# Batched attention over condition tokens with edge-label bias and residual addition

A Trainium2 kernel in raw Bass, and a series of changes to it. Each change is traced through the code, then its result is given.

The kernel walks over the batches in unrolled Python loops, one instruction stream per engine: sync moves data, TensorE multiplies into the PSUM tensors `gen`, `aff` and `tp`, and ScalarE, VectorE and GpSimd do the elementwise work. Float32 operands of the large products are split into a high and a low part, and three products are summed. Per batch, row sums become flags in `nzc`, go through `nz_dram`, and return broadcast in `nz`, which `add_query` uses to add the query term to the self features. Key products for a group of batches pass through `aff` into `gh` and `gl`; scores use `aff` as well, and attention sums use `gen` and `tp`, or `aff` in the last batch. All ordering between engines comes from counting semaphores, and the next batch's work is interleaved with the current one.

## The inputs

The reference program's inputs, by name, type and shape:

~~~text
x: float32 [16, 512, 512]
cond_1024: float32 [16, 512]
mask_BxSxSx11_ik0: int32 [16, 512, 512, 11]
L0_cond_W_self: float32 [512, 1024]
L0_cond_b_self: float32 [512]
L0_cond_w_bias: float32 [11]
L0_cond_b_bias: float32 []
L0_cond_Wq: float32 [2, 512, 512]
L0_cond_bq: float32 [2, 512]
L0_cond_Wk: float32 [2, 512, 512]
L0_cond_bk: float32 [2, 512]
L0_cond_Wout: float32 [2, 16, 32, 512]
L0_cond_bout: float32 [2, 512]
~~~

## The kernel

This version passes the check below. Parts that the changes do not touch are left out, as marked.

~~~python
from contextlib import ExitStack
import concourse.bass as bass
import numpy as np
from concourse import mybir
F32 = mybir.dt.float32
F32R = mybir.dt.float32r
I32 = mybir.dt.int32
ALU = mybir.AluOpType
ACT = mybir.ActivationFunctionType
AX_X = mybir.AxisListType.X
P = 128
F = 512
FC = F // P
N = 512
T = N // P
M = 20
L = 11
H = 16
DH = F // H
D = 2
H4 = P // DH
HG = H // H4
GD = HG * D
BLK = H4 * M
S = GD * BLK
SH = S // 2
QG = HG * H4
MA = 16
MR = M - MA
WC = HG + 1
XL = 2
FL = 1
G2 = HG // 2
GU = FC * G2
LG = 3
GB = 3
VD = 2 * H4 * D
NEG = -9000000000000000.0
SCALE = 1.0 / np.sqrt(DH)
def build(nc, B, a, out):
    KV = B * M
    VB_ROWS = (P // M) * M
    v_chunks = [(r, min(VB_ROWS, KV - r)) for r in range(0, KV, VB_ROWS)]
    with ExitStack() as ctx:
        def sb(name, shape, dt=F32, stack=ctx):
            return stack.enter_context(nc.sbuf_tensor(name, shape, dt))
        def sem(name):
            return ctx.enter_context(nc.semaphore(name))
        gen = ctx.enter_context(nc.psum_tensor("gen", [P, 2, 512], F32))
        aff = ctx.enter_context(nc.psum_tensor("aff", [P, 2, 2, 512], F32))
        tp = ctx.enter_context(nc.psum_tensor("tp", [P, 2, 512], F32))
# ... lines 52 to 120 left out
        zr = sb("zr", [P, T, P])
        sff.append(sb("sff1", [P, FC, N]))
        sff.append(sb("sff2", [P, FC, N]))
        va = sb("va", [P, HG, DH])
        vr = sb("vr", [P, HG, DH])
        kh_dram = nc.dram_tensor("kh_scratch", (P, B * GD * M), F32, kind="Internal").ap()
        c_dram = nc.dram_tensor("c_scratch", (B, S), F32, kind="Internal").ap()
        v_dram = nc.dram_tensor("v_scratch", (H4 * D, B, M, HG * DH), F32, kind="Internal").ap()
        nz_dram = nc.dram_tensor("nz_scratch", (B, N), F32, kind="Internal").ap()
        s_small, s_late, s_q_in, s_w2, s_kvx = sem("small_in"), sem("small_late_in"), sem("q_in"), sem("w2_in"), sem("kvx_in")
        s_w1 = [sem("w1_in0"), sem("w1_in1"), sem("w1_in2"), sem("w1_in3")]
        s_wk = [sem("wk_in0"), sem("wk_in1"), sem("wk_in2"), sem("wk_in3")]
        s_wo, s_wq, s_id = sem("wo_in"), sem("wq_in"), sem("ident_in")
        s_zero, s_w1h, s_w1l, s_kvh, s_kvl = sem("zeroed"), sem("w1_high"), sem("w1_low"), sem("kvx_high"), sem("kvx_low")
        s_wkh, s_wkl, s_woh, s_wol = sem("wk_high"), sem("wk_low"), sem("wo_high"), sem("wo_low")
        s_onesr, s_one, s_q, s_qrow, s_qt, s_qb = (sem("ones_set"), sem("one_set"), sem("q_ready"), sem("q_rows"),
                                                    sem("q_transposed"), sem("qb_done"))
        s_kvs, s_kvq = sem("kv_sums"), sem("kv_query")
        s_sfk, s_sfkf, s_sfkh, s_sfkl = sem("kv_feat"), sem("kv_feat_full"), sem("kv_feat_high"), sem("kv_feat_low")
        s_kp, s_k, s_cp, s_c4 = sem("k_ready"), sem("k_done"), sem("bqk_ready"), sem("bqk_done")
        s_bqp, s_bqd, s_bh, s_bl = sem("bq_with_bself"), sem("bq_blocks"), sem("bqk_high"), sem("bqk_low")
        s_vp, s_vc, s_bo = sem("v_ready"), sem("v_copied"), sem("bout_sum")
        s_cst, s_vst = sem("bqk_stored"), [sem("v_stored0"), sem("v_stored1"), sem("v_stored2")]
        s_xin = sem("x_in")
        s_out = [sem("out_stored0"), sem("out_stored1"), sem("out_stored2")]
        s_kst = [sem("kh_stored0"), sem("kh_stored1")]
        s_mskin, s_khin, s_cin, s_vin = sem("mask_in"), sem("kh_in"), sem("bqk_in"), sem("v_in")
        s_xn0, s_xnin, s_rsum, s_nzc, s_nzst, s_nzin = (sem("rows0_in"), sem("rows_in"), sem("row_sums"), sem("nonzero_rows"), sem("nonzero_stored"),
                                                 sem("nonzero_in"))
        s_xh, s_xl, s_xl1 = sem("x_high_done"), sem("x_low_done"), sem("x_low_done1")
        s_sf, s_sfq, s_sfh, s_sfl, s_sfl2 = (sem("sf_ready"), sem("sf_query_added"), sem("sf_high_done"), sem("sf_low_done"),
                                              sem("sf_low_done2"))
        s_bd = sem("k_blocks_done")
        s_g, s_gh, s_gl = sem("g_ready"), sem("g_high_done"), sem("g_low_done")
        s_aff, s_z, s_mx = sem("scores_ready"), sem("z_done"), sem("max_done")
        s_sub, s_exp, s_sum, s_rcp, s_wr, s_w = (sem("shifted"), sem("exp_done"), sem("sum_done"),
                                           sem("recip_done"), sem("rest_weights_done"), sem("weights_done"))
        s_tp, s_wt, s_wt3 = sem("transposed"), sem("wt_copied"), sem("last_wt_copied")
        s_vr, s_pv, s_u, s_relu, s_ya, s_y = (sem("v_rest_done"), sem("attn_ready"), sem("sum_sf_done"),
                                        sem("relu_done"), sem("x_added"), sem("out_done"))
        s_sub3, s_w3, s_bs, s_y3 = sem("last_shifted"), sem("last_weights_done"), sem("last_bosum_added"), sem("last_out_done")
        s_prod, s_vred, s_cond, s_neg, s_bx = (sem("label_prod"), sem("label_sum"), sem("cond_done"),
                                                     sem("edge_terms_done"), sem("bias_done"))
        starts = [0, *range(2, B, GB)]
        sizes = [e - b for b, e in zip(starts, starts[1:] + [B])]
        def group(b):
            return max(k for k, first in enumerate(starts) if first <= b)
        def next_group(b):
            return starts.index(b + 1) if b + 1 in starts else None
        block = ctx.enter_context(nc.Block())
        SMALL = 3
        LATE = 5
        WARM = 11
        XP = 2
        KEYS = (3, 3, 3, 1)
        def g_part(g, pair, u, r):
            f, k = u // G2, u % G2
            return g[:, 0:sizes[pair], f].rearrange("p b (g r e) -> p r b g e", g=HG, r=2)[:, r, :, 2 * k:2 * k + 2]
        def g_bank(pair, u, r):
            return aff[:, u % G2, r, 0:sizes[pair] * SH // 2].rearrange("p (b g e) -> p b g e", b=sizes[pair], g=2)
        def key_bank(g):
            return (gen if g % 4 < 2 else tp)[:, g % 2, 0:KV]
        def pv_bank(b, h):
            if b == B - 1:
                return aff[:, h // 2, h % 2, :]
            return (gen if h < 2 else tp)[:, h % 2, :]
        def chunk(b, c):
            return b * WC + c
        def wt(b, c):
            return zr[:] if c == 0 else z[b % 2][:, :, (c - 1) * P:c * P]
        LAST_ORDER = (1, 2, 0, 3, 4)
        def last_wt(c):
            k = LAST_ORDER.index(c)
            return (s_wt3, k // 2 + 1) if k % 2 else (s_wt, chunk(B - 1, k // 2 + 1))
        def last_tp(c):
            return chunk(B - 1, LAST_ORDER.index(c) + 1)
        def x_lows(n, c):
            if n == 0:
                return s_xl, c + 1
            if n == 1:
                return (s_xl, FC + c + 1) if c < XP else (s_xl1, c + 1 - XP)
            return (s_xl, FC + XP + (n - 2) * (FC - 1) + c + 1) if c < FC - 1 else (s_xl1, XP + n - 1)
# ... lines 203 to 210 left out
        def batches(body):
            for b in range(B):
                body(b, b % 2, b // 2, min(B - 1 - b, 2))
        @block.sync
        def _(sp):
            def load_x(b):
                sp.dma_start(x[:].rearrange("p c n -> p (c n)"), a["x"][bass.ds(b, 1)].rearrange("o p c n -> p (o c n)")).then_inc(s_xin, 16)
            def load_rows(b, half):
                sp.dma_start(xn[:], a["xn"][bass.ds(b, 1), :, 2 * half:2 * half + 2].rearrange("o p t f -> p (o t) f")).then_inc(s_xnin, 16)
            def store_nonzero(b):
                sp.wait_ge(s_nzc, b + 1)
                sp.dma_start(nz_dram[bass.ds(b, 1)].rearrange("o (p t) -> p (o t)", p=P), nzc[:]).then_inc(s_nzst, 16)
            def load_nonzero(b):
                sp.wait_ge(s_nzst, b * 16 + 16)
                sp.dma_start(nz[:], nz_dram[bass.ds(b, 1)].to_broadcast([P, N])).then_inc(s_nzin, 16)
            def load_mask(b):
                sp.dma_start(msk[:].rearrange("p t d m l -> p t (d m l)"),
                             a["mask"][bass.ds(b, 1)].rearrange("o t p e -> p (o t) e")).then_inc(s_mskin, 16)
            def load_k(pair):
                sp.dma_start(khc[:, 0:sizes[pair]].rearrange("p b g m -> p (b g m)"),
                             kh_dram[:, bass.ds(starts[pair] * GD * M, sizes[pair] * GD * M)]).then_inc(s_khin, 16)
            def load_c(b):
                sp.dma_start(cb[:], c_dram[bass.ds(b, 1)].to_broadcast([P, S])).then_inc(s_cin, 16)
            def load_v(b):
                for q in range(H4 * D):
                    r = q * MA
                    sp.dma_start(va[r:r + MA].rearrange("p j e -> p (j e)"),
                                 v_dram[q, bass.ds(b, 1), 0:MA].rearrange("o m e -> (o m) e")).then_inc(s_vin, 16)
                for q in range(H4 * D):
                    r = q * MR * HG
                    sp.dma_start(vrc[r:r + MR * HG],
                                 v_dram[q, bass.ds(b, 1), MA:M].rearrange("o m (j e) -> (o m j) e", j=HG)).then_inc(s_vin, 16)
            sp.dma_start(w2T, a["w2T"]).then_inc(s_w2, 16)
            sp.dma_start(qT[:], a["qT"]).then_inc(s_q_in, 16)
            sp.dma_start(kvx[:], a["kvx"]).then_inc(s_kvx, 16)
            sp.dma_start(ident[:], a["ident"]).then_inc(s_id, 16)
            for c in range(FC):
                sp.dma_start(w1raw[:, c], a["w1T"][:, c]).then_inc(s_w1[c], 16)
            for dst, src in ((bself, "bself"), (bkc, "bkc"), (bo, "bo")):
                sp.dma_start(dst[:], a[src]).then_inc(s_small, 16)
            for c in range(FC):
                sp.dma_start(wkT[:, c], a["wkT"][:, c]).then_inc(s_wk[c], 16)
            sp.dma_start(woT[:], a["woT"]).then_inc(s_wo, 16)
            load_x(0)
            sp.dma_start(xn0, a["xn"][0]).then_inc(s_xn0, 16)
            sp.dma_start(wq[:], a["wq"]).then_inc(s_wq, 16)
            sp.dma_start(bsrow[:], a["bself_row"].to_broadcast([P, F])).then_inc(s_late, 16)
            for dst, src in ((bqc, "bqc"), (bqd, "heads"), (wb, "wb"), (pmask, "pmask")):
# ... lines 259 to 274 left out
            def store_values(c):
                r, nr = v_chunks[c]
                sp.wait_ge(s_vc, D * (c + 1))
                sp.dma_start(v_rows[r:r + nr], vsb[0:nr, c % 2].rearrange("p h d g e -> p (h d) (g e)")).then_inc(s_vst[c], 16)
            store_values(0)
            sp.wait_ge(s_c4, 1)
            sp.dma_start(c_dram.rearrange("b (g m) -> g b m", g=D * QG), c4[:]).then_inc(s_cst, 16)
            sp.wait_ge(s_rsum, 3)
            load_rows(1, 1)
            sp.wait_ge(s_cst, 16)
            load_c(0)
            store_values(1)
            sp.wait_ge(s_neg, 3)
            load_mask(1)
            store_nonzero(1)
            load_rows(2, 0)
            store_values(2)
            sp.wait_ge(s_sfq, FC)
            load_nonzero(1)
            sp.wait_ge(s_neg, 6)
            load_mask(2)
            for c in range(len(v_chunks)):
                sp.wait_ge(s_vst[c], 16)
            load_v(0)
            def store_out(b):
                sp.wait_ge(s_ya, b * 16 + 16)
                sp.dma_start(out[bass.ds(b, 1)].rearrange("o p c n -> p (o c n)"),
                             sff[b % 3][:].rearrange("p c n -> p (c n)")).then_inc(s_out[b % 3], 16)
            def batch(b, slot, i, ahead):
                if b in starts[:-1]:
# ... lines 305 to 309 left out
                if ahead == 2:
# ... lines 311 to 313 left out
                        sp.wait_ge(*x_lows(1, XP - 1))
                    load_x(b + 2)
                    sp.wait_ge(s_rsum, b * 2 + 5)
                    load_rows(b + 2, 1)
                    if b > 0:
                        sp.wait_ge(s_prod, (b + 2) * LG)
                        load_mask(b + 2)
                if b > 0:
                    store_out(b - 1)
                if ahead == 2:
                    store_nonzero(b + 2)
                    load_rows(b + 3, 0)
                    sp.wait_ge(s_sfq, b * FC + 2 * FC)
                    load_nonzero(b + 2)
                if ahead >= 1:
                    sp.wait_ge(s_pv, b * HG + HG)
                    load_v(b + 1)
                else:
                    for j in (1, 2, 0, 3):
                        if j == 0:
                            sp.wait_ge(s_y, 1)
                        else:
                            sp.wait_ge(s_y3, j)
                        sp.dma_start(out[b, :, j], sff[b % 3][:, j, :]).then_inc(s_out[b % 3], 16)
                    for k in range(3):
                        stored = len(range(k, B, 3))
# ... lines 340 to 342 left out
        def _(pe):
            def ones_product():
                nc.tensor.matmul(tp[:, 0, :].rearrange("p (a b) -> p a b", a=FC), ones_r[:], ones_r[:].unsqueeze(1).to_broadcast([P, FC, P]),
                                 start=True, stop=True)
            def warm():
                pe.wait_ge(s_onesr, 1)
                for _ in range(WARM):
                    ones_product()
            def query():
                pe.wait_ge(s_q_in, 16)
                pe.wait_ge(s_w2, 16)
                for c in range(FC):
                    mm = nc.tensor.matmul(gen[0:B, 0, :], qT[:, c, :], w2T[:, c, :], start=(c == 0), stop=(c == FC - 1))
                mm.then_inc(s_q, 1)
            def query_columns():
                pe.wait_ge(s_id, 16)
                pe.wait_ge(s_qrow, 1)
                for f in range(FC):
                    mm = nc.tensor.transpose(gen[:, 0, f * B:(f + 1) * B], qrow[:, f * P:(f + 1) * P], ident[0:B, 0:B])
                mm.then_inc(s_qt, 1)
# ... lines 363 to 370 left out
                def sums(f, c):
                    cols = slice(f * P, (f + 1) * P)
                    return parts(aff[:, f // 2, f % 2, 0:KV], (w1h[:, c, cols], w1l[:, c, cols]), (kvh[:, c, :], kvl[:, c, :]),
                                 c == 0, c == FC - 1)
# ... lines 375 to 405 left out
            def bias_products():
                pe.wait_ge(s_bqd, 1)
                for g in range(GD):
                    pe.wait_ge(s_bl, g + 1)
                    nc.tensor.matmul(aff[0:D * QG, 0, 0, 0:KV], bqr[:, g, :], bh[:, g, :], start=(g == 0), stop=False)
                    mm = nc.tensor.matmul(aff[0:D * QG, 0, 0, 0:KV], bqr[:, g, :], bl[:, g, :], start=False, stop=(g == GD - 1))
                mm.then_inc(s_cp, 1)
# ... lines 413 to 425 left out
            def parts(acc, lhs, rhs, first, last):
                (lh, ll), (rh, rl) = lhs, rhs
                nc.tensor.matmul(acc, lh, rh, start=first, stop=False)
                nc.tensor.matmul(acc, lh, rl, start=False, stop=False)
                return nc.tensor.matmul(acc, ll, rh, start=False, stop=last)
            def self_feat(n, f, between=None):
                if f >= 2:
                    pe.wait_ge(s_sfq, n * FC + (f - 1))
                elif n >= 2:
                    pe.wait_ge(s_u, (n - 2) * HG + (f + 1))
# ... lines 436 to 445 left out
            def key_products(pair, u, first=False):
# ... lines 447 to 451 left out
                if u >= 2:
                    pe.wait_ge(s_gl, pair * GU + (u - 1))
                for hg in (2 * k, 2 * k + 1):
                    for d in range(D):
# ... lines 456 to 464 left out
                for half in range(2):
                    for f in range(FC):
                        sh, sl = sfh[:, f, t * P:(t + 1) * P], sfl[:, f, t * P:(t + 1) * P]
                        for i, (s, g) in enumerate(((sh, gh), (sh, gl), (sl, gh))):
                            mm = nc.tensor.matmul(aff[:, t % 2, half, 0:SH], s, g[:, b - starts[group(b)], f, half * SH:(half + 1) * SH],
                                                  start=(f == 0 and i == 0), stop=(f == FC - 1 and i == 2))
                    mm.then_inc(s_aff, 1)
            def scores(b, slot, pair, tiles):
                for t in tiles:
                    if b > 0 or t >= 2:
                        pe.wait_ge(s_z, b * T + (t - 1))
                    for f in range(FC):
                        if t == 0 and f == 0:
                            pe.wait_ge(s_gl, pair * GU + GU - 1)
                        elif t == 0 and f == FC - 1:
                            pe.wait_ge(s_gl, pair * GU + GU)
                        if t == 0 and f < FC - FL:
                            pe.wait_ge(s_sfl2, b * (FC - FL) + (f + 1))
                        elif t == 0:
                            pe.wait_ge(s_sfl, b * FL + FL)
                        sh, sl = sfh[:, f, t * P:(t + 1) * P], sfl[:, f, t * P:(t + 1) * P]
                        for i, (s, g) in enumerate(((sh, gh), (sh, gl), (sl, gh))):
                            for half in range(2):
                                mm = nc.tensor.matmul(aff[:, t % 2, half, 0:SH], s, g[:, b - starts[group(b)], f, half * SH:(half + 1) * SH],
                                                      start=(f == 0 and i == 0), stop=(f == FC - 1 and i == 2))
                    mm.then_inc(s_aff, 1)
            def transposes(b, slot, c):
                if c == WC - 1:
                    pe.wait_ge(s_sfq, (b + 1) * FC + FC - 1)
                elif c >= 2:
                    pe.wait_ge(s_wt, chunk(b, c - 1))
# ... lines 496 to 519 left out
            def last_chunk(b, slot):
                pe.wait_ge(*last_wt(1))
                pe.wait_ge(s_w3, 2)
                for t in range(T):
                    src = z[slot if t < T - 1 else 1 - slot]
                    mm = nc.tensor.transpose(wt_bank(b, WC - 1)[:, t * P:(t + 1) * P], src[:, t, (WC - 2) * P:(WC - 1) * P], ident[:])
                mm.then_inc(s_tp, 1)
            def start_sum(b, slot, j):
                pe.wait_ge(s_z, b * T + (T - 1 if j < 2 else T + j - 2))
                pe.wait_ge(s_bs, j + 1)
                nc.tensor.matmul(pv_bank(b, j), ident[:], sff[b % 3][:, j, :], start=True, stop=False)
            def attend_rest(b, slot):
                pe.wait_ge(s_vr, b + 1)
                if b < B - 1:
                    pe.wait_ge(s_wt, chunk(b, WC))
                    pe.wait_ge(s_sfq, (b + 1) * FC + FC)
                else:
                    pe.wait_ge(*last_wt(0))
                for h in range(H4):
                    r = slice(h * DH, (h + 1) * DH)
                    nc.tensor.matmul(pv_bank(b, h), vr[r].rearrange("p j e -> p (j e)"), wt(b, 0)[r], start=(b < B - 1), stop=False)
            def attend(b, chunks):
                if b == B - 1:
                    for j in chunks:
                        pe.wait_ge(*last_wt(j + 1))
                for h in range(H4):
                    r = slice(h * DH, (h + 1) * DH)
                    for j in chunks:
# ... lines 548 to 574 left out
            values(2, 1)
            def batch(b, slot, i, ahead):
                n = b + 1
                pair = next_group(b)
                if ahead == 0:
                    scores(b, slot, group(b), range(1, T - 1))
                    last_scores(b, slot)
                    pe.wait_ge(s_sfq, b * FC + FC)
                    start_sum(b, slot, 0)
                    start_sum(b, slot, 1)
# ... lines 585 to 611 left out
            def x_high(n):
                act.wait_ge(s_xin, n * 16 + 16)
                for c in range(FC):
                    nc.scalar.activation(xh[:, c, :], x[:, c, :], ACT.Copy).then_inc(s_xh, 1)
            def row_sums(n, half, count):
                act.wait_ge(s_xnin, count)
                act.wait_ge(s_nzc, n)
                for t in range(2):
                    last = nc.scalar.activation(xn[:, t, :], xn[:, t, :], ACT.Copy, accum_out=rsum[:, 2 * half + t:2 * half + t + 1])
                last.then_inc(s_rsum, 1)
# ... lines 622 to 628 left out
            def labels(n, some):
                for l in some:
                    last = nc.scalar.activation(prod[:, :, :, l], msk[:, :, :, :, l].rearrange("p t d m -> p t (d m)"), ACT.Copy, scale=wb[:, l:l + 1])
                last.then_inc(s_prod, 1)
            def sf_high(n, slot, f):
                act.wait_ge(s_sfq, n * FC + (f + 1))
                nc.scalar.activation(sfh[:, f, :], sff[n % 3][:, f, :], ACT.Copy).then_inc(s_sfh, 1)
            def k_blocks(pair):
                act.wait_ge(s_khin, pair * 16 + 16)
                for h in range(H4):
                    r = slice(h * DH, (h + 1) * DH)
                    last = nc.scalar.activation(bd[r, :, 0:sizes[pair], h % 2, :], khc[r, 0:sizes[pair]].rearrange("p b g m -> p g b m"), ACT.Copy)
                last.then_inc(s_bd, 1)
            def evict_g(pair, u):
                act.wait_ge(s_g, pair * GU + (u + 1))
                for r in range(2):
                    hi = nc.scalar.activation(g_part(gh, pair, u, r), g_bank(pair, u, r), ACT.Copy)
                hi.then_inc(s_gh, 1)
            def evict_wt(b, c):
                act.wait_ge(s_tp, last_tp(c) if b == B - 1 else chunk(b, c + 1))
                if b == B - 1 and c == LAST_ORDER[0]:
                    act.wait_ge(s_wr, b * T + T)
                nc.scalar.activation(wt(b, c), wt_bank(b, c).rearrange("p (t q) -> p t q", t=T), ACT.Copy).then_inc(s_wt, 1)
            def relu(b, slot, j):
                act.wait_ge(s_u, b * HG + (j + 1))
                nc.scalar.activation(sff[b % 3][:, j, :], sff[b % 3][:, j, :], ACT.Relu, bias=bosum[:, j:j + 1]).then_inc(s_relu, 1)
            def add_bosum(b, slot, j):
                if j == 0:
                    act.wait_ge(s_sfl2, (b + 1) * (FC - FL))
                    act.wait_ge(s_sfl, (b + 1) * FL)
                nc.scalar.activation(sff[b % 3][:, j, :], sff[b % 3][:, j, :], ACT.Identity, bias=bosum[:, j:j + 1]).then_inc(s_bs, 1)
            def last_relu(b, slot, j):
                act.wait_ge(s_pv, b * HG + (j + 1))
                nc.scalar.activation(sff[b % 3][:, j, :], pv_bank(b, j), ACT.Relu).then_inc(s_relu, 1)
# ... lines 663 to 680 left out
            def wk_high(c):
                act.wait_ge(s_wk[c], 16)
                nc.scalar.activation(wkh[:, c], wkT[:, c], ACT.Copy).then_inc(s_wkh, 1)
            def key_feat_high(c):
                act.wait_ge(s_sfkf, c + 1)
                nc.scalar.activation(sfkvh[:, c, :], sfkv[:, c].rearrange("p b m -> p (b m)"), ACT.Identity,
                                     bias=bself[:, c:c + 1]).then_inc(s_sfkh, 1)
# ... lines 688 to 752 left out
            def exponential(b, slot, t):
                act.wait_ge(s_sub, b * T + (t + 1))
                nc.scalar.activation(z[slot][:, t, :], z[slot][:, t, :], ACT.Exp).then_inc(s_exp, 1)
            def next_labels(n, k):
                if k == 0:
                    act.wait_ge(s_mskin, n * 16 + 16)
                    act.wait_ge(s_vred, n * D)
                labels(n, range(k, L, LG))
# ... lines 761 to 826 left out
        def _(dve):
            def row_sums(n, half, src, s_in, count):
                dve.wait_ge(s_in, count)
                nc.vector.tensor_reduce(rsum[:, 2 * half:2 * half + 2], src, AX_X, ALU.add).then_inc(s_rsum, 1)
            def nonzero(n, stored):
                dve.wait_ge(s_rsum, n * 2 + 2)
                if stored:
                    dve.wait_ge(s_nzst, n * 16)
                nc.vector.tensor_scalar(nzc[:], rsum[:], 0.0, None, ALU.not_equal).then_inc(s_nzc, 1)
            def add_query(n, slot, f):
                if f == 0:
                    dve.wait_ge(s_nzin, n * 16 + 16)
                    if n >= 3:
                        dve.wait_ge(s_out[n % 3], n // 3 * 16)
                dve.wait_ge(s_sf, n * FC + (f + 1))
                nc.vector.scalar_tensor_tensor(sff[n % 3][:, f, :], nz[:], qb[:, f, bass.ds(n, 1)], gen[:, f % 2, :],
                                               ALU.mult, ALU.add).then_inc(s_sfq, 1)
            def sf_low(n, slot):
                dve.wait_ge(s_sfh, n * FC + FC)
                nc.vector.tensor_tensor(sfl[:, FC - 1, :], sff[n % 3][:, FC - 1, :], sfh[:, FC - 1, :].bitcast(F32),
                                        ALU.subtract).then_inc(s_sfl, 1)
            def g_low(pair, u):
                dve.wait_ge(s_gh, pair * GU + (u + 1))
                for r in range(2):
                    lo = nc.vector.tensor_tensor(g_part(gl, pair, u, r), g_bank(pair, u, r), g_part(gh, pair, u, r).bitcast(F32), ALU.subtract)
                lo.then_inc(s_gl, 1)
            def last_evict_wt(c):
                dve.wait_ge(s_tp, last_tp(c))
                if c == LAST_ORDER[1]:
                    dve.wait_ge(s_wr, B * T)
                nc.vector.tensor_copy(wt(B - 1, c), wt_bank(B - 1, c).rearrange("p (t q) -> p t q", t=T)).then_inc(s_wt3, 1)
            def last_sub_max(b, slot, t):
                dve.wait_ge(s_mx, b * T + T + 1)
                zt = z[slot][:, t, :].rearrange("p (g m) -> p g m", m=M)
                nc.vector.tensor_tensor(zt, zt, mx[:, t, :].unsqueeze(2).to_broadcast([P, D * QG, M]), ALU.subtract).then_inc(s_sub3, 1)
            def last_normalise(b, slot, t):
                dve.wait_ge(s_rcp, b * T + (t + 1))
                for g in (slice(0, QG), slice(QG, D * QG)):
                    nc.vector.tensor_tensor(z[1 - slot][:, t, 0:HG * P].rearrange("p (g m) -> p g m", m=MA)[:, g],
                                            z[slot][:, t, :].rearrange("p (g m) -> p g m", m=M)[:, g, 0:MA],
                                            rcp[:, t, g].unsqueeze(2).to_broadcast([P, QG, MA]), ALU.mult).then_inc(s_w3, 1)
            def last_out(b, slot, j):
                dve.wait_ge(s_pv, b * HG + (j + 1))
                nc.vector.scalar_tensor_tensor(sff[b % 3][:, j, :], pv_bank(b, j), 0.0, x[:, j, :], ALU.max, ALU.add).then_inc(s_y3, 1)
            def add_sf(b, slot, j):
                dve.wait_ge(s_pv, b * HG + (j + 1))
                nc.vector.tensor_tensor(sff[b % 3][:, j, :], pv_bank(b, j), sff[b % 3][:, j, :], ALU.add).then_inc(s_u, 1)
            def label_sum(n, d):
                if d == 0:
                    dve.wait_ge(s_prod, n * LG + LG)
                    dve.wait_ge(s_neg, n * 3 + 3)
                nc.vector.tensor_reduce(bx[:, :, d, :], prod[:, :, d * M:(d + 1) * M], AX_X, ALU.add).then_inc(s_vred, 1)
            def label_mask(n):
                dve.wait_ge(s_mskin, n * 16 + 16)
                nc.vector.tensor_reduce(cond[:].rearrange("p t (d m) -> p t d m", d=D), msk[:], AX_X, ALU.add).then_inc(s_cond, 1)
            def shift(b, slot, t):
                dve.wait_ge(s_aff, b * T + (t + 1))
                dve.wait_ge(s_bx, b * T + (t + 1))
                zt = z[slot][:, t, :].rearrange("p (s e) -> p s e", s=2)
                nc.vector.tensor_tensor(zt, aff[:, t % 2, :, 0:SH], zt, ALU.add).then_inc(s_z, 1)
                dve.wait_ge(s_z, b * T + (t + 1))
                nc.vector.tensor_reduce(mx[:, t, :], z[slot][:, t, :].rearrange("p (g m) -> p g m", m=M), AX_X, ALU.max).then_inc(s_mx, 1)
            def last_shift(b, slot, half):
# ... lines 890 to 892 left out
                zt = z[slot][:, t, half * SH:(half + 1) * SH]
                nc.vector.tensor_tensor(zt, aff[:, t % 2, half, 0:SH], zt, ALU.add).then_inc(s_z, 1)
                dve.wait_ge(s_z, b * T + T + half)
                nc.vector.tensor_reduce(mx[:, t, heads], zt.rearrange("p (g m) -> p g m", m=M), AX_X, ALU.max).then_inc(s_mx, 1)
            def total(b, slot, t):
                dve.wait_ge(s_exp, b * T + (t + 1))
                nc.vector.tensor_reduce(rcp[:, t, :], z[slot][:, t, :].rearrange("p (g m) -> p g m", m=M), AX_X, ALU.add).then_inc(s_sum, 1)
                dve.wait_ge(s_sum, b * T + (t + 1))
                nc.vector.reciprocal(rcp[:, t, :], rcp[:, t, :]).then_inc(s_rcp, 1)
            def key(g):
                dve.wait_ge(s_kp, g + 1)
                nc.vector.tensor_scalar(kh[:, :, g, :], key_bank(g).rearrange("p (b m) -> p b m", m=M), bkc[:, g:g + 1], float(SCALE),
                                        ALU.add, ALU.mult).then_inc(s_k, 1)
            def query_bias(g):
                if g >= 3:
                    dve.wait_ge(s_bqp, g - 2)
                nc.vector.tensor_tensor_reduce(prod[:].rearrange("p t m l -> p (t m l)")[:, (g % 3) * F:(g % 3 + 1) * F],
                                               wq[:, g // D, g % D, :], bsrow[:], 1.0, bqc[:, g:g + 1],
                                               ALU.mult, ALU.add, bqp[:, g:g + 1]).then_inc(s_bqp, 1)
            nc.vector.memset(ones_r[:].bitcast(F32), 1.0).then_inc(s_onesr, 1)
            nc.vector.memset(one[:], 1.0).then_inc(s_one, 1)
# ... lines 914 to 931 left out
            def key_feat(f):
                whole = sfkv[:, f].rearrange("p b m -> p (b m)")
                dve.wait_ge(s_sfk, f + 1)
                nc.vector.tensor_tensor(whole, whole, aff[:, f // 2, f % 2, 0:KV], ALU.add).then_inc(s_sfkf, 1)
            def wk_low(c):
                dve.wait_ge(s_wkh, c + 1)
                nc.vector.tensor_tensor(wkl[:, c], wkT[:, c], wkh[:, c].bitcast(F32), ALU.subtract).then_inc(s_wkl, 1)
            def key_feat_low(f):
                dve.wait_ge(s_sfkh, f + 1)
                nc.vector.scalar_tensor_tensor(sfkvl[:, f, :], sfkv[:, f].rearrange("p b m -> p (b m)"), bself[:, f:f + 1], sfkvh[:, f, :].bitcast(F32),
                                               ALU.add, ALU.subtract).then_inc(s_sfkl, 1)
            def wo_low(c):
                dve.wait_ge(s_woh, c + 1)
                nc.vector.tensor_tensor(wol[:, c], woT[:, c], woh[:, c].bitcast(F32), ALU.subtract).then_inc(s_wol, 1)
# ... lines 946 to 963 left out
            dve.wait_ge(s_bo, 1)
            nc.vector.tensor_tensor(bosum[:], bosum[:], bself[:], ALU.add).then_inc(s_bo, 1)
            dve.wait_ge(s_wq, 16)
            dve.wait_ge(s_late, 16 * LATE)
            for g in range(FC):
# ... lines 969 to 971 left out
            def bias_low(g):
                dve.wait_ge(s_bqp, g + 1)
                dve.wait_ge(s_bh, g + 1)
                nc.vector.scalar_tensor_tensor(bl[:, g, :].rearrange("p (b m) -> p b m", m=M), kh[:, :, g, :], bqp[:, g:g + 1],
                                               bh[:, g, :].bitcast(F32).rearrange("p (b m) -> p b m", m=M), ALU.mult, ALU.subtract).then_inc(s_bl, 1)
            for g in range(FC):
                bias_low(g)
# ... lines 979 to 985 left out
            label_mask(0)
            dve.wait_ge(s_nzc, 1)
            row_sums(1, 0, xn[:], s_xnin, 16)
            g_low(0, 0)
# ... lines 990 to 1005 left out
            def x_low(n, c):
                dve.wait_ge(s_xh, n * FC + (c + 1))
                nc.vector.tensor_tensor(xl[:, c, :], x[:, c, :], xh[:, c, :].bitcast(F32), ALU.subtract).then_inc(s_xl1, 1)
            def first_batch(b, slot):
                n, other = b + 1, 1 - slot
# ... lines 1011 to 1017 left out
                shift(b, slot, 3)
                add_query(n, other, 0)
                total(b, slot, 2)
                total(b, slot, 3)
                dve.wait_ge(s_bx, T)
                label_sum(n, 0)
                label_sum(n, 1)
                add_query(n, other, 1)
                add_query(n, other, 2)
                label_mask(n + 1)
                add_query(n, other, FC - 1)
                sf_low(n, other)
                nonzero(n + 1, True)
                shift(n, other, 0)
                for j in range(HG):
                    add_sf(b, slot, j)
            def batch(b, slot, i, ahead):
                if b == 0:
                    return first_batch(b, slot)
                n, other = b + 1, 1 - slot
                next_g, pair = next_group(b) is not None, next_group(b)
                total(b, slot, 0)
                shift(b, slot, 1)
                if ahead >= 1:
                    x_low(n, FC - 1)
# ... lines 1043 to 1069 left out
                dve.wait_ge(s_bx, b * T + T)
                label_sum(n, 0)
                label_sum(n, 1)
                if next_g:
                    g_low(pair, 4)
                    g_low(pair, 5)
                    g_low(pair, 6)
                add_query(n, other, FC - 1)
                if next_g:
                    g_low(pair, 7)
                sf_low(n, other)
                if ahead == 2:
                    nonzero(b + 2, True)
                    label_mask(b + 2)
                shift(n, other, 0)
                for j in range(HG):
                    add_sf(b, slot, j)
            batches(batch)
        @block.gpsimd
        def _(pool):
            def x_low(n, c):
                pool.wait_ge(s_xh, n * FC + (c + 1))
                nc.gpsimd.tensor_tensor(xl[:, c, :], x[:, c, :], xh[:, c, :].bitcast(F32), ALU.subtract).then_inc(s_xl, 1)
            def sf_low(n, slot, f):
                pool.wait_ge(s_sfh, n * FC + (f + 1))
                nc.gpsimd.tensor_tensor(sfl[:, f, :], sff[n % 3][:, f, :], sfh[:, f, :].bitcast(F32), ALU.subtract).then_inc(s_sfl2, 1)
            def bias(n, slot, t):
                nc.gpsimd.tensor_tensor(
                    z[slot][:, t, :].rearrange("p (q e) -> p q e", q=QG), cb[:].rearrange("p (q e) -> p q e", q=QG),
                    bx[:, t].rearrange("p d m -> p (d m)").unsqueeze(1).to_broadcast([P, QG, D * M]), ALU.add).then_inc(s_bx, 1)
            def heads(v, t, m):
                return v[:, t, :].unsqueeze(2).to_broadcast([P, D * QG, m])
            def zt(slot, t):
                return z[slot][:, t, :].rearrange("p (g m) -> p g m", m=M)
            def sub_max(b, slot, t):
                pool.wait_ge(s_mx, b * T + (t + 1))
                nc.gpsimd.tensor_tensor(zt(slot, t), zt(slot, t), heads(mx, t, M), ALU.subtract).then_inc(s_sub, 1)
            def normalise_rest(b, slot, t):
                pool.wait_ge(s_rcp, b * T + (t + 1))
                nc.gpsimd.tensor_tensor(zr[:, t, :].rearrange("p (q m j) -> p q m j", m=MR, j=HG),
                                        z[slot][:, t, :].rearrange("p (j q m) -> p q m j", j=HG, m=M)[:, :, MA:, :],
                                        rcp[:, t, :].rearrange("p (j q) -> p q j", j=HG).unsqueeze(2).to_broadcast([P, H4 * D, MR, HG]),
                                        ALU.mult).then_inc(s_wr, 1)
            def normalise(b, slot, t):
                pool.wait_ge(s_wr, b * T + (t + 1))
                nc.gpsimd.tensor_tensor(z[slot][:, t, 0:HG * P].rearrange("p (g m) -> p g m", m=MA), zt(slot, t)[:, :, 0:MA],
                                        heads(rcp, t, MA), ALU.mult).then_inc(s_w, 1)
            def value_rest(b):
                pool.wait_ge(s_vin, b * (16 * VD) + 16 * VD)
                nc.gpsimd.tensor_tensor(vr[:], vrc[:].unsqueeze(1).to_broadcast([P, HG, DH]),
                                        pmask[:].unsqueeze(2).to_broadcast([P, HG, DH]), ALU.mult).then_inc(s_vr, 1)
            def add_x(b):
                pool.wait_ge(s_relu, b * HG + HG)
                nc.gpsimd.dma_start(sff[b % 3][:].rearrange("p c n -> p (c n)"), a["x"][bass.ds(b, 1)].rearrange("o p c n -> p (o c n)"),
                                    accum_op=ALU.add).then_inc(s_ya, 16)
            pool.wait_ge(s_wkl, FC)
            for c in range(FC):
                x_low(0, c)
            sf_low(0, 0, 0)
            sf_low(0, 0, 1)
            sf_low(0, 0, 2)
            pool.wait_ge(s_vred, D)
            pool.wait_ge(s_cin, 16)
            pool.wait_ge(s_vp, D * len(v_chunks))
            bias(0, 0, 0)
            bias(0, 0, 1)
            bias(0, 0, 2)
            def batch(b, slot, i, ahead):
# ... lines 1138 to 1146 left out
                else:
                    if ahead >= 1:
                        x_low(n, 0)
                        x_low(n, 1)
                    pool.wait_ge(s_pv, b * HG)
                    normalise_rest(b, slot, 0)
                    normalise(b, slot, 0)
# ... lines 1154 to 1164 left out
                if ahead >= 1:
                    normalise(b, slot, 3)
                value_rest(b)
                if b > 0:
                    add_x(b - 1)
                if ahead >= 1:
                    for f in range(FC - FL):
                        sf_low(n, other, f)
                    pool.wait_ge(s_vred, n * D + D)
                    pool.wait_ge(s_cin, n * 16 + 16)
                    for t in range(T):
                        bias(n, other, t)
                    sub_max(n, other, 0)
                else:
                    pool.wait_ge(s_relu, b * HG + 1)
                    nc.gpsimd.tensor_tensor(sff[b % 3][:, 0, :], sff[b % 3][:, 0, :], x[:, 0, :], ALU.add).then_inc(s_y, 1)
            batches(batch)
def kernel(x, cond_1024, mask_BxSxSx11_ik0, L0_cond_W_self, L0_cond_b_self, L0_cond_w_bias, L0_cond_b_bias,
           L0_cond_Wq, L0_cond_bq, L0_cond_Wk, L0_cond_bk, L0_cond_Wout, L0_cond_bout):
    import concourse.bacc as bacc
    from concourse.bass_utils import run_bass_kernel_spmd
    f32 = np.float32
    B = x.shape[0]
    x, q, adj = np.asarray(x), np.asarray(cond_1024), np.asarray(mask_BxSxSx11_ik0)
    Ws, Wq, Wk, Wo = (np.asarray(v) for v in (L0_cond_W_self, L0_cond_Wq, L0_cond_Wk, L0_cond_Wout))
    bq, bk, bo, bs = (np.asarray(v) for v in (L0_cond_bq, L0_cond_bk, L0_cond_bout, L0_cond_b_self))
    wbias, bbias = np.asarray(L0_cond_w_bias), np.asarray(L0_cond_b_bias)
    def chunked(wT):
        return np.ascontiguousarray(wT.reshape(FC, P, *wT.shape[1:]).swapaxes(0, 1))
# ... lines 1194 to 1220 left out
    ins["pmask"] = np.tile(np.eye(HG, dtype=f32), (H4 * D * MR, 1))
    nc = bacc.Bacc("TRN2", target_bir_lowering=False, num_devices=1, dynamic_dma_scratch_size=8192)
    aps = {}
    for name, v in ins.items():
        aps[name] = nc.dram_tensor(f"in_{name}", v.shape, mybir.dt.from_np(v.dtype), kind="ExternalInput").ap()
    out = nc.dram_tensor("out_y", (B, P, FC, N), F32, kind="ExternalOutput").ap()
# ... lines 1227 to 1231 left out
~~~

## The check

Each version is built for the chip and then run in the instruction-level simulator with its race detector on. The run must end, and the outputs must be finite and agree with the reference within bounds. A version can fail by a data race (a PSUM bank conflict among them), a semaphore race, a deadlock, NaN or inf, wrong values, a read of memory that it has not written, or a refusal by the build. The simulator fills memory that was never written with NaN and refuses most reads of bytes that still belong to an earlier tile.

## Change 1, to the kernel above

~~~diff
--- before.py
+++ after.py
@@ -150,6 +150,7 @@
         s_xh, s_xl, s_xl1 = sem("x_high_done"), sem("x_low_done"), sem("x_low_done1")
         s_sf, s_sfq, s_sfh, s_sfl, s_sfl2 = (sem("sf_ready"), sem("sf_query_added"), sem("sf_high_done"), sem("sf_low_done"),
                                               sem("sf_low_done2"))
+        s_sfd = sem("sf_low_part")
         s_bd = sem("k_blocks_done")
         s_g, s_gh, s_gl = sem("g_ready"), sem("g_high_done"), sem("g_low_done")
         s_aff, s_z, s_mx = sem("scores_ready"), sem("z_done"), sem("max_done")
@@ -289,7 +290,7 @@
             store_nonzero(1)
             load_rows(2, 0)
             store_values(2)
-            sp.wait_ge(s_sfq, FC)
+            sp.wait_ge(s_sfl, FL)
             load_nonzero(1)
             sp.wait_ge(s_neg, 6)
             load_mask(2)
@@ -323,7 +324,7 @@
                 if ahead == 2:
                     store_nonzero(b + 2)
                     load_rows(b + 3, 0)
-                    sp.wait_ge(s_sfq, b * FC + 2 * FC)
+                    sp.wait_ge(s_sfl, (b + 2) * FL)
                     load_nonzero(b + 2)
                 if ahead >= 1:
                     sp.wait_ge(s_pv, b * HG + HG)
@@ -532,7 +533,7 @@
                 pe.wait_ge(s_vr, b + 1)
                 if b < B - 1:
                     pe.wait_ge(s_wt, chunk(b, WC))
-                    pe.wait_ge(s_sfq, (b + 1) * FC + FC)
+                    pe.wait_ge(s_sfl, (b + 1) * FL + FL)
                 else:
                     pe.wait_ge(*last_wt(0))
                 for h in range(H4):
@@ -842,9 +843,11 @@
                 nc.vector.scalar_tensor_tensor(sff[n % 3][:, f, :], nz[:], qb[:, f, bass.ds(n, 1)], gen[:, f % 2, :],
                                                ALU.mult, ALU.add).then_inc(s_sfq, 1)
             def sf_low(n, slot):
+                f = FC - 1
                 dve.wait_ge(s_sfh, n * FC + FC)
-                nc.vector.tensor_tensor(sfl[:, FC - 1, :], sff[n % 3][:, FC - 1, :], sfh[:, FC - 1, :].bitcast(F32),
-                                        ALU.subtract).then_inc(s_sfl, 1)
+                nc.vector.tensor_tensor(gen[:, f % 2, :], gen[:, f % 2, :], sfh[:, f, :].bitcast(F32), ALU.subtract).then_inc(s_sfd, 1)
+                dve.wait_ge(s_sfd, n + 1)
+                nc.vector.scalar_tensor_tensor(sfl[:, f, :], nz[:], qb[:, f, bass.ds(n, 1)], gen[:, f % 2, :], ALU.mult, ALU.add).then_inc(s_sfl, 1)
             def g_low(pair, u):
                 dve.wait_ge(s_gh, pair * GU + (u + 1))
                 for r in range(2):
@@ -1027,7 +1030,6 @@
                 label_mask(n + 1)
                 add_query(n, other, FC - 1)
                 sf_low(n, other)
-                nonzero(n + 1, True)
                 shift(n, other, 0)
                 for j in range(HG):
                     add_sf(b, slot, j)
@@ -1114,6 +1116,10 @@
                 pool.wait_ge(s_wr, b * T + (t + 1))
                 nc.gpsimd.tensor_tensor(z[slot][:, t, 0:HG * P].rearrange("p (g m) -> p g m", m=MA), zt(slot, t)[:, :, 0:MA],
                                         heads(rcp, t, MA), ALU.mult).then_inc(s_w, 1)
+            def nonzero(n):
+                pool.wait_ge(s_rsum, n * 2 + 2)
+                pool.wait_ge(s_nzst, n * 16)
+                nc.gpsimd.tensor_scalar(nzc[:], rsum[:], 0.0, 0.5, ALU.is_equal, ALU.is_lt).then_inc(s_nzc, 1)
             def value_rest(b):
                 pool.wait_ge(s_vin, b * (16 * VD) + 16 * VD)
                 nc.gpsimd.tensor_tensor(vr[:], vrc[:].unsqueeze(1).to_broadcast([P, HG, DH]),
@@ -1174,6 +1180,8 @@
                     pool.wait_ge(s_cin, n * 16 + 16)
                     for t in range(T):
                         bias(n, other, t)
+                        if t == 0 and ahead == 2:
+                            nonzero(b + 2)
                     sub_max(n, other, 0)
                 else:
                     pool.wait_ge(s_relu, b * HG + 1)
~~~

The change forms the last `sfl` chunk through `gen` in `sf_low`, switches three waits from `s_sfq` to `s_sfl`, removes `nonzero` from `first_batch`, and adds a gpsimd `nonzero`. Two things are to be checked: whether `gen[:, 1]` stays untouched by other writers until `sf_low` has finished with it, and whether `nzc` is written and `s_nzc` raised exactly once per batch.

`FC - 1` is 3, so `sf_low` works in `gen[:, 1]`, and `dve.wait_ge(s_sfd, n + 1)` puts its read after its write. `pv_bank(b, 1)` is that bank for every batch but the last, and `attend_rest` waits for `s_sfl` at b + 2, raised by the second instruction of `sf_low` for b + 1. The attention products come after it; this place does not break.

`store_nonzero(b)` waits for `s_nzc` at b + 1, one increment per row. `store_values(2)` needs a third chunk after two of 120 rows, so B exceeds 12 and batch 1 has `ahead == 2`. There the Vector `batch` keeps `nonzero(b + 2, True)` and Pool adds `nonzero(b + 2)`: both write row 3, each after `s_rsum` at 8 and `s_nzst` at 48. When Pool's write raises `s_nzc` to 4, sync issues the DMA that reads `nzc` and ends by taking `s_nzst` to 64. Vector's 48 is already met, so it overwrites `nzc` under that read. The surplus increment also releases `store_nonzero(4)` early, but only in batch 2.

Verdict: it fails with a data race.

Result: the version failed with a data race.

~~~text
RaceCondition: Single-core race (core 0)
WRITE(nzc) without proper synchronization with prior op READ(nzc) that updates nonzero_stored to 64, but this WRITE only waited on nonzero_stored >= 48. The prior op is SDMA packets on HWDGE queue of SP (qSPDynamicHW) engines 0,1,2,3,4,5,6,7,8,9,10,11,12,13,14,15 (#87 on engine 0).
Prior Instruction I-176 :  SP DMACopy wait:S[nonzero_rows]>=4 out=[dt.float32@nz_scratch_set+1536:[[4, 128], [1, 4]]] in=[dt.float32@nzc_set:[[4, 128], [1, 4]]] queue=qSPDynamicHW mode=Copy oob_is_err=True cce_op=AluOpType.bypass single_packet=False ant_dge_precooked=True  update:S[nonzero_stored]+=16
[cut]
~~~

## Change 2, to the kernel above

~~~diff
--- before.py
+++ after.py
@@ -289,7 +289,7 @@
             store_nonzero(1)
             load_rows(2, 0)
             store_values(2)
-            sp.wait_ge(s_sfq, FC)
+            sp.wait_ge(s_sfl, FL)
             load_nonzero(1)
             sp.wait_ge(s_neg, 6)
             load_mask(2)
~~~

The change makes the sync engine wait for `s_sfl` at `FL`, instead of `s_sfq` at `FC`, before `load_nonzero(1)`. Two things are to be checked: whether that count of `s_sfl` implies that every batch 0 read of `nz` has finished, and whether `sf_low` for batch 0 can complete without any load queued behind the wait.

`nz` is read in `add_query`, which raises `s_sfq` once per chunk. For batch 0, `sf_high` waits for `s_sfq` at f + 1 and raises `s_sfh`; `sf_low` waits for `s_sfh` at `FC`, which is 4, and raises `s_sfl` to `FL`, which is 1. A count of 1 therefore follows the fourth `sf_high`, which needed `s_sfq` at 4. All four reads of `nz` have finished when `load_nonzero(1)` is issued.

Directly behind the wait stand `load_nonzero(1)`, `load_mask(2)` and `load_v(0)`; the printed loads of `batch` serve batches after batch 0. The first feeds `add_query(n, other, 0)` in `first_batch`, placed after `shift(b, slot, 3)`, which waits for `s_aff` at 4; `scores` at tile 0 itself waits for `s_sfl` at 1. `label_mask(n + 1)` comes later on the same queue, and `next_labels` for row 2 also needs `s_vred` at 4, from `label_sum(n, 1)` after that shift. The values feed the attention products, which need the softmax weights, and Pool's `value_rest(0)`, placed after `normalise(b, slot, 3)`, which needs the scores through `s_wr` and `s_rcp`; the Vector `sf_low` itself waits on `s_sfh`. Each of these consumers lies downstream of `sf_low` for batch 0, so no circle forms.

Verdict: it passes the check.

Result: the version passed the check.

## Change 3, to the kernel above

~~~diff
--- before.py
+++ after.py
@@ -323,7 +323,7 @@
                 if ahead == 2:
                     store_nonzero(b + 2)
                     load_rows(b + 3, 0)
-                    sp.wait_ge(s_sfq, b * FC + 2 * FC)
+                    sp.wait_ge(s_sfl, (b + 2) * FL)
                     load_nonzero(b + 2)
                 if ahead >= 1:
                     sp.wait_ge(s_pv, b * HG + HG)
~~~

The change makes the sync engine's `batch` wait for `s_sfl` at `(b + 2) * FL`, instead of a count of `s_sfq`, before `load_nonzero(b + 2)`. Two things are to be checked: whether `sf_low` for batch `b + 1` can complete without any load queued behind the wait, and whether that count implies that all reads of `nz` for batch `b + 1` have finished.

In the sync `batch`, `store_nonzero(b + 2)` stands two lines above the changed wait and itself waits for `s_nzc` at b + 3. That increment comes from the Vector engine: `nonzero(n + 1, True)` in `first_batch`, `nonzero(b + 2, True)` in `batch`. Both stand directly after `sf_low(n, other)` with n = b + 1. The Trainium skill, "PSUM — Partial Sum Buffer", states that VectorE's queue is strict FIFO, so `sf_low` has passed its own wait and been started before `nonzero` runs. When sync reaches the new wait, the instruction that raises `s_sfl` to b + 2 is already under way and needs no later load.

`nz` for batch b + 1 is read by four `add_query` calls, which bring `s_sfq` to (b + 2) * 4. `sf_high` for f = 3 waits for exactly that count before its `s_sfh` increment, and `sf_low` waits for `s_sfh` at (b + 2) * 4. With `FL` equal to 1, `s_sfl` at b + 2 follows all four reads. `load_nonzero(b + 2)` then overwrites values no longer needed.

Verdict: it passes the check.

Result: the version passed the check.

## Change 4, to the kernel above

~~~diff
--- before.py
+++ after.py
@@ -474,10 +474,8 @@
                     if b > 0 or t >= 2:
                         pe.wait_ge(s_z, b * T + (t - 1))
                     for f in range(FC):
-                        if t == 0 and f == 0:
-                            pe.wait_ge(s_gl, pair * GU + GU - 1)
-                        elif t == 0 and f == FC - 1:
-                            pe.wait_ge(s_gl, pair * GU + GU)
+                        if t == 0:
+                            pe.wait_ge(s_gl, pair * GU + (f + 1) * G2)
                         if t == 0 and f < FC - FL:
                             pe.wait_ge(s_sfl2, b * (FC - FL) + (f + 1))
                         elif t == 0:
~~~

The change makes `scores`, at tile 0, wait for `s_gl` once per feature chunk, at `pair * GU + (f + 1) * G2`, in place of two waits near the full count. Two things are to be checked: whether each count covers the parts of `gh` and `gl` read for that `f`, and whether `aff[:, 0]` holds no key product still to be read when `scores` first writes it.

`GU` is 8 and `G2` is 2, and in `g_part` unit u belongs to f = u // 2. Chunk f is filled by units 2f and 2f + 1. `g_low` raises `s_gl` once per unit, after waiting for that unit's `s_gh`. The count `pair * GU + (f + 1) * G2` therefore covers both units of chunk f in `gh` and `gl`, and the operands are ready.

`g_bank` puts unit u in `aff[:, u % G2, r]`, so units 0, 2, 4 and 6 use `aff[:, 0]`, which is also the score tile for t = 0. At f = 0 the new wait asks only for two units. `key_products` for unit 7 waits for `s_gl` at 6, which covers units 0 to 5. Unit 6 may still be unread by `evict_g` on ScalarE and by `g_low` on VectorE. In batch 0 the `s_z` wait is skipped at t = 0, and `s_sfl2` at 1 counts Pool's `sfl` chunk, not key units. The first score matmul can thus write `aff[:, 0, 0]` while `evict_g` reads unit 6 there; the count of 8 is asked only at f = 3. The Trainium skill, "PSUM — Partial Sum Buffer", calls such an access a bank collision, which the hardware does not arbitrate.

Verdict: it fails with a data race.

Result: the version failed with a data race.

~~~text
PsumBankConflict: PSUM bank conflict (core 0): PE WRITE(aff) and the earlier Activation READ(aff) both use PSUM bank 2, partitions 0-31, and nothing orders them: the earlier instruction is Activation instruction #75 and engine PE is only synchronized with Activation instructions through #73. Two engines may not access one 2048-byte PSUM bank within the same 32-partition quadrant at the same time, reads included and whether or not their bytes overlap (here partitions 0-127 on Activation and 0-127 on PE): the bank is one single-ported RAM per partition and the hardware does not arbitrate. On trn2 the NEFF runs to completion and NRT reports TRAINIUM_NC_ERROR_TYPE_PSUM_COLLISION (NRT_EXEC_COMPLETED_WITH_ERR, code 1004), a colliding read can return corrupted data and a colliding Activation or DVE write is mostly dropped; measured for every pairing of a PE write, an Activation read or write and a DVE read or write in one block, clean across quadrants and across banks. Order the two with a semaphore wait, or put them on different banks. (neuron-cc's scheduler fences such pairs, in a pass concourse does not run; Tile serializes the accesses to each PSUM bank.)
[cut]
~~~

## Change 5, on top of change 3

~~~diff
--- before.py
+++ after.py
@@ -150,6 +150,7 @@
         s_xh, s_xl, s_xl1 = sem("x_high_done"), sem("x_low_done"), sem("x_low_done1")
         s_sf, s_sfq, s_sfh, s_sfl, s_sfl2 = (sem("sf_ready"), sem("sf_query_added"), sem("sf_high_done"), sem("sf_low_done"),
                                               sem("sf_low_done2"))
+        s_sfd = sem("sf_low_part")
         s_bd = sem("k_blocks_done")
         s_g, s_gh, s_gl = sem("g_ready"), sem("g_high_done"), sem("g_low_done")
         s_aff, s_z, s_mx = sem("scores_ready"), sem("z_done"), sem("max_done")
@@ -289,7 +290,7 @@
             store_nonzero(1)
             load_rows(2, 0)
             store_values(2)
-            sp.wait_ge(s_sfq, FC)
+            sp.wait_ge(s_sfl, FL)
             load_nonzero(1)
             sp.wait_ge(s_neg, 6)
             load_mask(2)
@@ -532,7 +533,7 @@
                 pe.wait_ge(s_vr, b + 1)
                 if b < B - 1:
                     pe.wait_ge(s_wt, chunk(b, WC))
-                    pe.wait_ge(s_sfq, (b + 1) * FC + FC)
+                    pe.wait_ge(s_sfl, (b + 1) * FL + FL)
                 else:
                     pe.wait_ge(*last_wt(0))
                 for h in range(H4):
@@ -842,9 +843,11 @@
                 nc.vector.scalar_tensor_tensor(sff[n % 3][:, f, :], nz[:], qb[:, f, bass.ds(n, 1)], gen[:, f % 2, :],
                                                ALU.mult, ALU.add).then_inc(s_sfq, 1)
             def sf_low(n, slot):
+                f = FC - 1
                 dve.wait_ge(s_sfh, n * FC + FC)
-                nc.vector.tensor_tensor(sfl[:, FC - 1, :], sff[n % 3][:, FC - 1, :], sfh[:, FC - 1, :].bitcast(F32),
-                                        ALU.subtract).then_inc(s_sfl, 1)
+                nc.vector.tensor_tensor(gen[:, f % 2, :], gen[:, f % 2, :], sfh[:, f, :].bitcast(F32), ALU.subtract).then_inc(s_sfd, 1)
+                dve.wait_ge(s_sfd, n + 1)
+                nc.vector.scalar_tensor_tensor(sfl[:, f, :], nz[:], qb[:, f, bass.ds(n, 1)], gen[:, f % 2, :], ALU.mult, ALU.add).then_inc(s_sfl, 1)
             def g_low(pair, u):
                 dve.wait_ge(s_gh, pair * GU + (u + 1))
                 for r in range(2):
@@ -1079,7 +1082,6 @@
                     g_low(pair, 7)
                 sf_low(n, other)
                 if ahead == 2:
-                    nonzero(b + 2, True)
                     label_mask(b + 2)
                 shift(n, other, 0)
                 for j in range(HG):
@@ -1114,6 +1116,10 @@
                 pool.wait_ge(s_wr, b * T + (t + 1))
                 nc.gpsimd.tensor_tensor(z[slot][:, t, 0:HG * P].rearrange("p (g m) -> p g m", m=MA), zt(slot, t)[:, :, 0:MA],
                                         heads(rcp, t, MA), ALU.mult).then_inc(s_w, 1)
+            def nonzero(n):
+                pool.wait_ge(s_rsum, n * 2 + 2)
+                pool.wait_ge(s_nzst, n * 16)
+                nc.gpsimd.tensor_scalar(nzc[:], rsum[:], 0.0, 0.5, ALU.is_equal, ALU.is_lt).then_inc(s_nzc, 1)
             def value_rest(b):
                 pool.wait_ge(s_vin, b * (16 * VD) + 16 * VD)
                 nc.gpsimd.tensor_tensor(vr[:], vrc[:].unsqueeze(1).to_broadcast([P, HG, DH]),
@@ -1174,6 +1180,8 @@
                     pool.wait_ge(s_cin, n * 16 + 16)
                     for t in range(T):
                         bias(n, other, t)
+                        if t == 0 and ahead == 2:
+                            nonzero(b + 2)
                     sub_max(n, other, 0)
                 else:
                     pool.wait_ge(s_relu, b * HG + 1)
~~~

The change forms the last `sfl` chunk through `gen` in `sf_low`, switches two more waits to `s_sfl`, removes `nonzero` from the Vector engine's `batch`, and adds a gpsimd `nonzero`. Two things are to be checked: whether `nzc` is written and `s_nzc` raised exactly once per batch, and whether `gen[:, 1]` stays untouched by other writers until `sf_low` has finished with it.

In batch 0, n is 1 and `first_batch` still calls `nonzero(n + 1, True)`, so the Vector engine computes row 2. Pool's `nonzero(b + 2)` stands under `ahead == 2`, batch 0 included, and computes row 2 too. Each writes `nzc` after `s_rsum` at 6 and `s_nzst` at 32, then raises `s_nzc`. `store_nonzero(2)` waits for `s_nzc` at 3. When Pool's write supplies the third increment, sync issues the DMA that reads `nzc`; its completion takes `s_nzst` to 48. Vector's wait for 32 is already met, so it writes `nzc` while that DMA reads it. The fourth increment also satisfies `store_nonzero(3)` too early, a second fault reached only in batch 1.

`sf_low` works in `gen[:, 1]`, since `FC - 1` is 3, and `s_sfd` orders its two instructions. `pv_bank(b, 1)` reuses the bank, but `attend_rest` waits for `s_sfl` at b + 2, raised by the second instruction for batch b + 1. That place holds; the double write of `nzc` is the race.

Verdict: it fails with a data race.

Result: the version failed with a data race.

~~~text
RaceCondition: Single-core race (core 0)
WRITE(nzc) without proper synchronization with prior op READ(nzc) that updates nonzero_stored to 48, but this WRITE only waited on nonzero_stored >= 32. The prior op is SDMA packets on HWDGE queue of SP (qSPDynamicHW) engines 0,1,2,3,4,5,6,7,8,9,10,11,12,13,14,15 (#63 on engine 0).
Prior Instruction I-142 :  SP DMACopy wait:S[nonzero_rows]>=3 out=[dt.float32@nz_scratch_set+1024:[[4, 128], [1, 4]]] in=[dt.float32@nzc_set:[[4, 128], [1, 4]]] queue=qSPDynamicHW mode=Copy oob_is_err=True cce_op=AluOpType.bypass single_packet=False ant_dge_precooked=True  update:S[nonzero_stored]+=16
[cut]
~~~
